# A change to a kernel

A Trainium2 kernel in Tile for eight cores. Each change is traced through the code before it is run; then its result is given, and at the end why.

## The inputs

From the reference program:

~~~python
kernel_name = 'mk_seq_postln_d1_jaxref_r4_8f288c'
_drawn_inputs = setup_float32
def setup_float32(seed: int=0):
    np.random.seed(seed)
    _w = jnp.asarray
    def _L0_attn_setup():
        import jax, jax.numpy as jnp
        import numpy as np
        B, T, D = (8, 1024, 256)
        def _ssm_scan(a_bc, bx):
            def combine(e1, e2):
                a1, u1 = e1
                a2, u2 = e2
                return (a1 * a2, a2 * u1 + u2)
            _, y = jax.lax.associative_scan(combine, (a_bc, bx), axis=1)
            return y
        key = jax.random.key(0)
        k_x, k_a, k_b, k_w, k_bo = jax.random.split(key, 5)
        x = jax.random.normal(k_x, (B, T, D), dtype=jnp.float32)
        a = jax.random.normal(k_a, (D,), dtype=jnp.float32) * 0.5
        b = jax.random.normal(k_b, (D,), dtype=jnp.float32)
        w_out = jax.random.normal(k_w, (D, D), dtype=jnp.float32) * (1.0 / np.sqrt(D))
        b_out = jax.random.normal(k_bo, (D,), dtype=jnp.float32) * 0.01
        return {'x': x, 'a': a, 'b': b, 'w_out': w_out, 'b_out': b_out}
    _L0_attn_in = _L0_attn_setup()
    def _L0_ffn_setup():
        import jax, jax.numpy as jnp
        import numpy as np
        N_EXPERTS = 8
        TOP_K = 2
        key = jax.random.key(0)
        k1, k2, k3, k4 = jax.random.split(key, 4)
        B, T, C, H, E = (2, 512, 256, 1024, N_EXPERTS)
        x = jax.random.normal(k1, (B, T, C), dtype=jnp.float32)
        router_w = jax.random.normal(k2, (E, C), dtype=jnp.float32) * 0.02
        w1 = jax.random.normal(k3, (E, C, H), dtype=jnp.float32) * (1.0 / np.sqrt(C))
        w2 = jax.random.normal(k4, (E, H, C), dtype=jnp.float32) * (1.0 / np.sqrt(H))
        return {'x': x, 'router_w': router_w, 'w1': w1, 'w2': w2}
    _L0_ffn_in = _L0_ffn_setup()
    _d = {'L0_attn_x': _L0_attn_in['x'], 'L0_attn_a': _L0_attn_in['a'], 'L0_attn_b': _L0_attn_in['b'], 'L0_attn_w_out': _L0_attn_in['w_out'], 'L0_attn_b_out': _L0_attn_in['b_out'], 'L0_ffn_router_w': _L0_ffn_in['router_w'], 'L0_ffn_w1': _L0_ffn_in['w1'], 'L0_ffn_w2': _L0_ffn_in['w2']}
    _x0 = _d['L0_attn_x']
    _d['L0_attn_x'] = jax.random.normal(jax.random.fold_in(jax.random.key(0), 1), (8, 512, 256), dtype=_x0.dtype)
    del _x0
    return _d
def setup_float32(seed=0):
    import zlib
    import numpy as np
    out = dict(_drawn_inputs(seed))
    spreads = {}
    factors = {}
    for name, (base, spread) in spreads.items():
        noise = np.random.default_rng([zlib.crc32(name.encode()), seed]).standard_normal(out[name].shape)
        drawn = base * np.exp(spread * noise) if base else spread * noise
        out[name] = jnp.asarray(drawn.astype(out[name].dtype))
    for name, factor in factors.items():
        out[name] = (out[name] * factor).astype(out[name].dtype)
    return out
def setup_inputs():
    return {k: jnp.asarray(v).astype(jnp.bfloat16) for k, v in setup_float32(0).items()}
~~~

## The kernel

This version passes the check below. Lines that stand in the diff are not repeated here, as marked.

~~~python
from concourse import mybir
import concourse.bass as bass
from concourse.dve_ops import TENSOR_SCALAR_MUL_SAT
from concourse.libnrt import PhysicalAddress, get_dma_mask_from_physical, physical_to_logical_core_id
AF = mybir.ActivationFunctionType
ALU = mybir.AluOpType
AX = mybir.AxisListType
ET = mybir.EngineType
BF = mybir.dt.bfloat16
F32 = mybir.dt.float32
# ... lines 11 to 16 stand in the diff
    for p in range(128):
        if physical_to_logical_core_id(p, arm.node_id_4) == logical:
            return p
    raise ValueError("no such core")
def kernel(tc, ins, outs):
    nc = tc.nc
    out = outs[0]
    x, a, b = ins["L0_attn_x"], ins["L0_attn_a"], ins["L0_attn_b"]
# ... lines 25 to 33 stand in the diff
        rr = cp.tile([8, 256], BF, name="rr")
        bor = cp.tile([1, 256], BF, name="bor")
        w1t = [cp.tile([128, 2, 1024], BF, name=f"w1_{e}") for e in range(8)]
        w2t = [cp.tile([128, 8, 256], BF, name=f"w2_{e}") for e in range(8)]
# ... lines 38 to 191 stand in the diff
                th = sp.tile([128, 2], F32, name=f"th{h}", tag="th")
                nc.scalar.activation(th[:], d[:], AF.Tanh, scale=0.5)
# ... lines 194 to 240 stand in the diff
                hT[h, e] = ht
                for hh in range(2):
                    t = ph.tile([128, 4, 256], F32, name=f"h{h}{e}{hh}", tag="h")
                    for q in range(4):
                        k = 128 * (4 * hh + q)
                        for dc in range(2):
                            nc.tensor.matmul(t[:, q, :].shape_from_register(shp[h][e]), w1t[e][:, dc, k:k + 128],
                                             xc[h, e][:, dc, :].shape_from_register(shp[h][e]),
                                             start=dc == 0, stop=dc == 1)
                    nc.scalar.activation(ht[:, 4 * hh:4 * hh + 4, :].shape_from_register(sha[h][e]),
                                         t[:].shape_from_register(sha[h][e]), AF.Gelu)
            def mm2(h, e):
                y = py.tile([128, 2, 256], F32, name=f"y{h}{e}", tag="y")
                for dc in range(2):
                    for hc in range(8):
                        nc.tensor.matmul(y[:, dc, :].shape_from_register(shp[h][e]),
                                         w2t[e][:, hc, 128 * dc:128 * dc + 128],
                                         hT[h, e][:, hc, :].shape_from_register(shp[h][e]),
                                         start=hc == 0, stop=hc == 7)
                with tc.tile_critical(name=f"ye{h}{e}", done={(sem, 1): [y, yT[h]]}):
                    nc.vector.custom_op(
# ... lines 262 to 308 stand in the diff
                    base = arm.logical - rank
                    dst = PhysicalAddress.from_phys(phys_of(arm, base), node_id=arm.node_id_4)
                    if rank != 0:
                        m = get_dma_mask_from_physical(arm.pa.phys, dst.phys)
                        for i in (2 * h, 2 * h + 1):
                            cc.remote_dma(ev[i][:, rank - 1, :], mine[i][:], remote_sem=cc.sems[i], pid=dst.pnc,
                                          routing_id=dst.rid, dma_engine_mask=m)
                    else:
                        cc.wait_entry_barrier(synchronizes=[e[:] for e in ev[2 * h:2 * h + 2]])
                        for i in (2 * h, 2 * h + 1):
                            tot = sum(bin(get_dma_mask_from_physical(phys_of(arm, base + r), dst.phys)).count("1")
                                      for r in range(1, 8))
# ... lines 321 to 342 stand in the diff
                    f()
                if i + 1 < len(seq):
                    mm1(*seq[i + 1])
# ... lines 346 to 348 stand in the diff
~~~

## The check

Each version is built for the chip and then run in the instruction-level simulator with its race detector on. The run must end, and the outputs must be finite and agree with the reference within bounds. A version can fail by a data race, a semaphore race, a deadlock, NaN or inf, wrong values, a read of memory that it has not written, or a refusal by the build. The simulator fills memory that was never written with NaN and refuses most reads of bytes that still belong to an earlier tile. Tile gives a tile its slot at its first write; tiles of one tag take their slots in the order in which the code first writes them, while other ready work may be reordered; a deadlock over slots is found when the kernel is built.

## Change 1, to the kernel above

~~~diff
--- before.py
+++ after.py
@@ -11,6 +11,7 @@
 I32 = mybir.dt.int32
 U32 = mybir.dt.uint32
 FMAX = 3.3895e38
+from contextlib import ExitStack
 def input_shard_spec():
     return {"L0_attn_x": (("core_a", "core_b", "hbm"), None, None)}
 def phys_of(arm, logical):
@@ -25,9 +26,8 @@
     w_out, b_out, rw = ins["L0_attn_w_out"], ins["L0_attn_b_out"], ins["L0_ffn_router_w"]
     w1, w2 = ins["L0_ffn_w1"], ins["L0_ffn_w2"]
     with tc.sbuf_pool(name="c", bufs=1) as cp, tc.sbuf_pool(name="s", bufs=2) as sp, \
-            tc.psum_pool(name="ph", bufs=2) as ph, tc.psum_pool(name="py", bufs=1) as py, \
-            tc.psum_pool(name="pm", bufs=3) as pm:
-        nc.scalar.preload_act_table(AF.Gelu)
+            tc.psum_pool(name="py", bufs=1) as py, tc.psum_pool(name="pm", bufs=3) as pm:
+        pst = ExitStack()
         abr = cp.tile([6, 128], BF, name="abr")
         xn = cp.tile([128, 4, 256], BF, name="xn")
         wo = cp.tile([128, 2, 256], BF, name="wo")
@@ -38,154 +38,146 @@
         xv = x[0].rearrange("(c p) d -> p c d", p=128)
         nc.sync.dma_start(out=xn[:, 0:2, :], in_=xv[:, 0:2, :])
         nc.scalar.dma_start(out=abr[0:2, :], in_=a.rearrange("(c p) -> c p", p=128))
+        nc.sync.dma_start(out=wo[:], in_=w_out.rearrange("(c p) e -> p c e", p=128))
         nc.scalar.dma_start(out=abr[2:4, :], in_=b.rearrange("(c p) -> c p", p=128))
         nc.scalar.dma_start(out=abr[4:6, :], in_=b_out.rearrange("(c p) -> c p", p=128))
-        nc.sync.dma_start(out=wo[:], in_=w_out.rearrange("(c p) e -> p c e", p=128))
         nc.sync.dma_start(out=rr[:], in_=rw[:, :])
+        nc.sync.dma_start(out=bor[:], in_=b_out.rearrange("(o d) -> o d", o=1))
         nc.sync.dma_start(out=xn[:, 2:4, :], in_=xv[:, 2:4, :])
-        nc.sync.dma_start(out=bor[:], in_=b_out.rearrange("(o d) -> o d", o=1))
         for e in range(8):
             nc.sync.dma_start(out=w1t[e][:], in_=w1[e].rearrange("(c p) h -> p c h", p=128))
             nc.sync.dma_start(out=w2t[e][:], in_=w2[e].rearrange("(c p) h -> p c h", p=128))
+        nc.scalar.preload_act_table(AF.Gelu)
         ones = cp.tile([128, 128], BF, name="ones")
         ident = cp.tile([128, 128], BF, name="ident")
         tri = cp.tile([128, 128], BF, name="tri")
         iota8 = cp.tile([128, 8], F32, name="iota8")
         iot = cp.tile([128, 512], BF, name="iot")
-        ones8 = cp.tile([128, 8], F32, name="ones8")
-        mhalf = cp.tile([128, 4], F32, name="mhalf")
+        m256 = cp.tile([1, 8], BF, name="m256")
+        cmin = cp.tile([1, 2, 8], F32, name="cmin")
+        mhalf = cp.tile([128, 1], F32, name="mhalf")
         nc.vector.memset(ones[:], 1.0)
-        nc.vector.memset(ones8[:], 1.0)
         nc.vector.memset(mhalf[:], -0.5)
+        nc.vector.memset(m256[:], -256.0)
+        nc.vector.memset(cmin[:, 0, :], 1.0)
+        nc.vector.memset(cmin[:, 1, :], 0.0)
         nc.gpsimd.affine_select(ident[:], ones[:], pattern=[[1, 128]], base=0, channel_multiplier=-1,
                                 compare_op=ALU.is_equal, fill=0.0)
         nc.gpsimd.affine_select(tri[:], ones[:], pattern=[[1, 128]], base=0, channel_multiplier=-1,
                                 compare_op=ALU.is_ge, fill=0.0)
         nc.gpsimd.iota(iota8[:], pattern=[[1, 8]], base=0, channel_multiplier=0,
                        allow_small_or_imprecise_dtypes=True)
-        nc.gpsimd.iota(iot[:], pattern=[[1, 512]], base=-256, channel_multiplier=0,
+        nc.gpsimd.iota(iot[:], pattern=[[1, 512]], base=-255, channel_multiplier=0,
                        allow_small_or_imprecise_dtypes=True)
         yT = [cp.tile([128, 2, 768], BF, name=f"yT{h}") for h in range(2)]
-        cnt = [cp.tile([1, 16], I32, name=f"cnt{h}") for h in range(2)]
+        xg = [cp.tile([128, 2, 768], BF, name=f"xg{h}") for h in range(2)]
+        for h in range(2):
+            nc.gpsimd.memset(xg[h][:, :, 512:513], 0.0)
+        cnt = [cp.tile([1, 2, 8], I32, name=f"cnt{h}") for h in range(2)]
         mine = [cp.tile([128, 256], BF, name=f"mine{c}") for c in range(4)]
         ev = [cp.tile([128, 7, 256], BF, name=f"ev{c}") for c in range(4)]
         sem = tc.alloc_semaphore("dyn", fresh=True)
         with tc.collective(replica_groups=[list(range(8))], shared_outs=[e[:] for e in ev], sems=4) as cc, \
                 tc.manual_schedule(engines={ET.PE, ET.Activation, ET.DVE}):
-            tp = pm.tile([128, 6], BF, name="tpab", tag="m")
-            nc.tensor.transpose(tp[:], abr[:], ident[0:6, 0:6])
             col = cp.tile([128, 6], F32, name="col")
-            nc.vector.tensor_copy(col[:], tp[:])
             ah = cp.tile([128, 2], F32, name="ah")
-            nc.scalar.activation(ah[:], col[:, 0:2], AF.Tanh)
             bobc = cp.tile([128, 2, 128], BF, name="bobc")
-            for dc in range(2):
-                nc.vector.tensor_scalar(bobc[:, dc, :], ones[:], col[:, 4 + dc:5 + dc], None, ALU.mult)
             Wb = cp.tile([128, 2, 256], BF, name="Wb")
             rT = cp.tile([128, 2, 8], BF, name="rT")
             Rn = cp.tile([128, 8], F32, name="Rn")
             WRb = cp.tile([128, 2, 8], F32, name="WRb")
-            xT, z, zb, x1b = [None] * 4, [None] * 4, [None] * 4, [None] * 4
+            xT, xps, z, zb, x1b, sps = ([None] * 4 for _ in range(6))
             mv = cp.tile([128, 4, 2], F32, name="mv")
-            ve = cp.tile([128, 4], F32, name="ve")
             rstd = cp.tile([128, 4], F32, name="rstd")
             nmr = cp.tile([128, 4], F32, name="nmr")
             lg = cp.tile([128, 4, 8], F32, name="lg")
             m8 = cp.tile([128, 4, 8], F32, name="m8")
             ix = cp.tile([128, 4, 8], U32, name="ix")
-            def prep_w():
-                t = pm.tile([128, 2, 8], BF, name="tr", tag="m")
-                for ec in range(2):
-                    nc.tensor.transpose(t[:, ec, :], rr[:, 128 * ec:128 * ec + 128], ident[0:8, 0:8])
-                nc.vector.tensor_copy(rT[:], t[:])
-                t = pm.tile([128, 2, 256], BF, name="tw", tag="m")
-                for dc in range(2):
-                    for ec in range(2):
-                        nc.tensor.transpose(t[:, dc, 128 * ec:128 * ec + 128], wo[:, ec, 128 * dc:128 * dc + 128], ident[:])
-                for dc in range(2):
-                    nc.scalar.activation(Wb[:, dc, :], t[:, dc, :], AF.Identity, scale=col[:, 2 + dc:3 + dc])
-                t = pm.tile([128, 3, 8], F32, name="twr", tag="m")
-                for dc in range(2):
-                    for ec in range(2):
-                        nc.tensor.matmul(t[:, dc, :], wo[:, ec, 128 * dc:128 * dc + 128], rT[:, ec, :], start=ec == 0, stop=ec == 1)
-                for ec in range(2):
-                    nc.tensor.matmul(t[:, 2, :], ones[:], rT[:, ec, :], start=ec == 0, stop=ec == 1)
-                for dc in range(2):
-                    nc.vector.tensor_scalar(WRb[:, dc, :], t[:, dc, :], col[:, 2 + dc:3 + dc], None, ALU.mult)
-                nc.vector.tensor_scalar(Rn[:], t[:, 2, :], -1.0, None, ALU.mult)
-            def front_t(c):
-                t = pm.tile([128, 2, 128], BF, name=f"tx{c}", tag="m")
+            Pk, wk, xc, nreg, oreg, dg = {}, {}, {}, {}, {}, {}
+            def warm(pool, n):
+                t = pool.tile([128, 128], F32, name=nc.get_next_instruction_name().replace("-", "_"), tag="m")
+                for _ in range(n):
+                    nc.tensor.matmul(t[:], ones[:], ones[:], start=True, stop=True)
+            def front_t(c, pool):
+                t = pool.tile([128, 2, 128], BF, name=f"tx{c}", tag="m")
                 for dc in range(2):
                     nc.tensor.transpose(t[:, dc, :], xn[:, c, 128 * dc:128 * dc + 128], ident[:])
+                xps[c] = t
                 xT[c] = cp.tile([128, 2, 128], BF, name=f"xT{c}")
                 nc.scalar.copy(xT[c][:], t[:])
-            def front_s(c):
+            def front_s(c, direct):
                 z[c] = cp.tile([128, 2, 128], F32, name=f"z{c}")
+                src = xps[c] if direct else xT[c]
                 for dc in range(2):
                     init = 0.0 if c == 0 else z[c - 1][:, dc, 127:128]
                     nc.vector.tensor_tensor_scan(z[c][:, dc, :], ah[:, dc:dc + 1].to_broadcast([128, 128]),
-                                                 xT[c][:, dc, :], init, ALU.mult, ALU.add)
+                                                 src[:, dc, :], init, ALU.mult, ALU.add)
+            def front_z(c):
                 zb[c] = cp.tile([128, 2, 128], BF, name=f"zb{c}")
                 nc.scalar.copy(zb[c][:], z[c][:])
-            def front_b(c):
-                t = pm.tile([128, 264], F32, name=f"sl{c}", tag="m")
-                s = t[:, 0:256]
+            def front_m(c, pool):
+                t = pool.tile([128, 264], F32, name=f"sl{c}", tag="m")
+                s, l = t[:, 0:256], t[:, 256:264]
+                for dc in range(2):
+                    nc.tensor.matmul(l, xT[c][:, dc, :], rT[:, dc, :], start=dc == 0, stop=False)
+                for dc in range(2):
+                    nc.tensor.matmul(l, bobc[:, dc, :], rT[:, dc, :], start=False, stop=False)
+                for dc in range(2):
+                    nc.tensor.matmul(l, z[c][:, dc, :], WRb[:, dc, :], start=False, stop=dc == 1)
                 nc.tensor.matmul(s, ident[:], xn[:, c, :], start=True, stop=False)
                 nc.tensor.matmul(s, ones[0:1, :], bor[:], start=False, stop=False)
                 for dc in range(2):
                     nc.tensor.matmul(s, zb[c][:, dc, :], Wb[:, dc, :], start=False, stop=dc == 1)
-                l = t[:, 256:264]
-                for dc in range(2):
-                    nc.tensor.matmul(l, xT[c][:, dc, :], rT[:, dc, :], start=dc == 0, stop=False)
-                for dc in range(2):
-                    nc.tensor.matmul(l, bobc[:, dc, :], rT[:, dc, :], start=False, stop=False)
-                for dc in range(2):
-                    nc.tensor.matmul(l, z[c][:, dc, :], WRb[:, dc, :], start=False, stop=dc == 1)
+                sps[c] = t
+            def rsq(mvt, rs, nm, c):
+                nc.gpsimd.scalar_tensor_tensor(rs[:, c:c + 1], mvt[:, c, 1:2], 1e-5, mhalf[:], ALU.add, ALU.pow)
+                nc.gpsimd.tensor_scalar(nm[:, c:c + 1], mvt[:, c, 0:1], rs[:, c:c + 1], -1.0, ALU.mult, ALU.mult)
+            def front_l(c):
+                t = sps[c]
+                s, l = t[:, 0:256], t[:, 256:264]
                 st = sp.tile([128, 6], F32, name=f"st{c}", tag="st")
                 nc.vector.bn_stats(st[:], s)
                 nc.vector.bn_aggr(mv[:, c, :], st[:])
-                nc.gpsimd.tensor_scalar(ve[:, c:c + 1], mv[:, c, 1:2], 1e-5, None, ALU.add)
-                nc.gpsimd.tensor_tensor(rstd[:, c:c + 1], ve[:, c:c + 1], mhalf[:, 0:1], ALU.pow)
-                nc.gpsimd.tensor_scalar(nmr[:, c:c + 1], mv[:, c, 0:1], rstd[:, c:c + 1], -1.0, ALU.mult, ALU.mult)
+                rsq(mv, rstd, nmr, c)
                 nc.vector.scalar_tensor_tensor(lg[:, c, :], Rn[:], mv[:, c, 0:1], l, ALU.mult, ALU.add)
                 nc.vector.max(m8[:, c, :], lg[:, c, :])
                 nc.vector.max_index(ix[:, c, :], m8[:, c, :], lg[:, c, :])
                 x1b[c] = cp.tile([128, 256], BF, name=f"x1b{c}")
                 nc.scalar.activation(x1b[c][:], s, AF.Identity, bias=nmr[:, c:c + 1], scale=rstd[:, c:c + 1])
-            Pk, wk, xc, nreg, oreg, dg = {}, {}, {}, {}, {}, {}
-            def route(h):
+            def route(h, pool):
                 c0 = 2 * h
-                ixf = sp.tile([128, 2, 2], F32, name=f"ixf{h}", tag="ixf")
-                nc.vector.tensor_copy(ixf[:], ix[:, c0:c0 + 2, 0:2])
+                i8 = iota8[:].unsqueeze(1).unsqueeze(1).to_broadcast([128, 2, 2, 8])
+                ib = ix[:, c0:c0 + 2, 0:2].unsqueeze(3).to_broadcast([128, 2, 2, 8])
                 oh = sp.tile([128, 2, 2, 8], BF, name=f"oh{h}", tag="oh")
-                nc.vector.tensor_tensor(oh[:], iota8[:].unsqueeze(1).unsqueeze(1).to_broadcast([128, 2, 2, 8]),
-                                        ixf[:].unsqueeze(3).to_broadcast([128, 2, 2, 8]), ALU.is_equal)
-                sel = sp.tile([128, 2, 8], BF, name=f"sel{h}", tag="sel")
-                nc.vector.tensor_tensor(sel[:], oh[:, :, 0, :], oh[:, :, 1, :], ALU.add)
-                t = pm.tile([128, 3, 8], F32, name=f"cum{h}", tag="m")
-                nc.tensor.matmul(t[:, 0, :], tri[:], sel[:, 0, :], start=True, stop=True)
-                nc.tensor.matmul(t[:, 1, :], tri[:], sel[:, 1, :], start=True, stop=False)
-                nc.tensor.matmul(t[:, 1, :], ones[:], sel[:, 0, :], start=False, stop=True)
-                nc.tensor.matmul(t[:, 2, :], ones[:], sel[:, 0, :], start=True, stop=False)
-                nc.tensor.matmul(t[:, 2, :], ones[:], sel[:, 1, :], start=False, stop=True)
-                inc = sp.tile([128, 8], F32, name=f"inc{h}", tag="inc")
-                nc.vector.tensor_tensor_scan(inc[:], ones8[:], t[:, 2, :], 0.0, ALU.mult, ALU.add)
-                off = sp.tile([128, 8], F32, name=f"off{h}", tag="off")
-                nc.vector.scalar_tensor_tensor(off[:], inc[:], -257.0, t[:, 2, :], ALU.add, ALU.subtract)
-                po = sp.tile([128, 2, 8], F32, name=f"po{h}", tag="po")
-                nc.vector.tensor_tensor(po[:], t[:, 0:2, :], off[:].unsqueeze(1).to_broadcast([128, 2, 8]), ALU.add)
+                gt = sp.tile([128, 2, 2, 8], BF, name=f"gt{h}", tag="gt")
+                nc.vector.tensor_tensor(oh[:], i8, ib, ALU.is_equal)
+                nc.vector.tensor_tensor(gt[:], i8, ib, ALU.is_gt)
+                t = pool.tile([128, 4, 8], F32, name=f"cum{h}", tag="m")
+                mm = nc.tensor.matmul
+                jk = [(j, k) for j in range(2) for k in range(2)]
+                for q in range(2):
+                    mm(t[:, q, :], ones[0:1, :], m256[:], start=True, stop=False)
+                    for j, k in jk:
+                        if j <= q:
+                            mm(t[:, q, :], tri[:] if j == q else ones[:], oh[:, j, k, :], start=False, stop=False)
+                    for j, k in jk:
+                        mm(t[:, q, :], ones[:], gt[:, j, k, :], start=False, stop=(j, k) == (1, 1))
+                for j, k in jk:
+                    mm(t[:, 2, :], ones[:], oh[:, j, k, :], start=(j, k) == (0, 0), stop=(j, k) == (1, 1))
+                for j, k in jk:
+                    mm(t[:, 3, :], ones[:], gt[:, j, k, :], start=(j, k) == (0, 0), stop=(j, k) == (1, 1))
                 pr = sp.tile([128, 2, 2, 8], F32, name=f"pr{h}", tag="pr")
-                nc.vector.tensor_tensor(pr[:], oh[:], po[:].unsqueeze(2).to_broadcast([128, 2, 2, 8]), ALU.mult)
+                nc.vector.tensor_tensor(pr[:], oh[:], t[:, 0:2, :].unsqueeze(2).to_broadcast([128, 2, 2, 8]), ALU.mult)
                 pos = sp.tile([128, 2, 2], F32, name=f"pos{h}", tag="pos")
                 nc.vector.tensor_reduce(pos[:], pr[:], AX.X, ALU.add)
-                nc.vector.tensor_scalar(cnt[h][0:1, 0:8], t[0:1, 2, :], 1.0, None, ALU.max)
-                nc.vector.tensor_scalar(cnt[h][0:1, 8:16], off[0:1, :], 257.0, None, ALU.add)
+                nc.vector.tensor_tensor(cnt[h][:], t[0:1, 2:4, :], cmin[:], ALU.max)
                 for j in range(2):
-                    p1 = cp.tile([128, 512], BF, name=f"P1_{h}{j}")
-                    p2 = cp.tile([128, 512], BF, name=f"P2_{h}{j}")
-                    nc.vector.tensor_scalar(p1[:], iot[:], pos[:, j, 0:1], None, ALU.is_equal)
-                    nc.vector.tensor_scalar(p2[:], iot[:], pos[:, j, 1:2], None, ALU.is_equal)
-                    Pk[h, j] = (p1, p2)
+                    for k in range(2):
+                        p = cp.tile([128, 512], BF, name=f"P{h}{j}{k}")
+                        nc.vector.tensor_scalar(p[:], iot[:], pos[:, j, k:k + 1], None, ALU.is_equal)
+                        Pk[h, j, k] = p
+            def weights(h):
+                c0 = 2 * h
                 d = sp.tile([128, 2], F32, name=f"d{h}", tag="d")
                 nc.gpsimd.tensor_tensor(d[:], m8[:, c0:c0 + 2, 0], m8[:, c0:c0 + 2, 1], ALU.subtract)
                 nc.gpsimd.tensor_tensor(d[:], d[:], rstd[:, c0:c0 + 2], ALU.mult)
@@ -194,47 +186,48 @@
                 w = cp.tile([128, 2, 2], F32, name=f"wk{h}")
                 nc.gpsimd.tensor_scalar(w[:, :, 0], th[:], 0.5, 0.5, ALU.mult, ALU.add)
                 nc.gpsimd.tensor_scalar(w[:, :, 1], th[:], -0.5, 0.5, ALU.mult, ALU.add)
-                wk[h] = w
                 for j in range(2):
-                    for i in range(2):
-                        g = cp.tile([128, 128], BF, name=f"dg{h}{j}{i}")
-                        nc.gpsimd.tensor_scalar(g[:], ident[:], w[:, j, i:i + 1], None, ALU.mult)
-                        dg[h, j, i] = g
+                    for k in range(2):
+                        g = cp.tile([128, 128], BF, name=f"dg{h}{j}{k}")
+                        nc.gpsimd.tensor_scalar(g[:], ident[:], w[:, j, k:k + 1], None, ALU.mult)
+                        dg[h, j, k] = g
             shp = {h: [nc.tensor.shape_register(8 * h + e) for e in range(8)] for h in range(2)}
             sha = {h: [nc.scalar.shape_register(8 * h + e) for e in range(8)] for h in range(2)}
             shv = {h: [nc.vector.shape_register(16 * h + e) for e in range(16)] for h in range(2)}
             def dispatch(h):
-                ps = []
-                for dc in range(2):
-                    t = ph.tile([128, 1024], F32, name=f"xp{h}{dc}", tag="h")
+                for dc in range(2):
+                    t = pm.tile([128, 512], F32, name=f"xp{h}{dc}", tag="m")
                     for j in range(2):
-                        for i in range(2):
-                            nc.tensor.matmul(t[:, 0:512], x1b[2 * h + j][:, 128 * dc:128 * dc + 128], Pk[h, j][i][:],
-                                             start=j + i == 0, stop=j + i == 2)
-                    nc.vector.memset(t[:, 512:513], 0.0)
-                    ps.append(t)
-                _, v = nc.values_load_multi_w_load_instructions(
-                    cnt[h][0:1, 0:16], engines=[ET.PE, ET.Activation, ET.DVE], min_val=0, max_val=512,
-                    skip_runtime_bounds_check_because="counts and offsets of 512 slots, computed in range")
-                n, off = v[:8], v[8:]
+                        for k in range(2):
+                            nc.tensor.matmul(t[:], x1b[2 * h + j][:, 128 * dc:128 * dc + 128], Pk[h, j, k][:],
+                                             start=j + k == 0, stop=j + k == 2)
+                    if dc == 0:
+                        nc.scalar.copy(xg[h][:, dc, 0:512], t[:])
+                    else:
+                        nc.vector.tensor_copy(xg[h][:, dc, 0:512], t[:])
+            def loads(h):
+                kw = dict(min_val=0, max_val=512,
+                          skip_runtime_bounds_check_because="counts and offsets of 512 slots, computed in range")
+                _, n = nc.values_load_multi_w_load_instructions(
+                    cnt[h][0:1, 0, :], engines=[ET.PE, ET.Activation, ET.DVE], **kw)
+                _, off = nc.values_load_multi_w_load_instructions(cnt[h][0:1, 1, :], engines=[ET.DVE], **kw)
                 nreg[h], oreg[h] = n, off
                 for g in range(0, 8, 4):
-                    nc.vector.move_shape(shv[h][g:g + 4], [[(1, n[e]), (1, 1), (1, 1), (1, 1)] for e in range(g, g + 4)])
-                    nc.tensor.move_shape(shp[h][g:g + 4], [[(1, n[e]), (1, 1), (1, 1), (1, 1)] for e in range(g, g + 4)])
-                    nc.scalar.move_shape(sha[h][g:g + 4], [[(1, n[e]), (256, 4), (1, 1), (1, 1)] for e in range(g, g + 4)])
+                    r = range(g, g + 4)
+                    nc.tensor.move_shape(shp[h][g:g + 4], [[(1, n[e]), (1, 1), (1, 1), (1, 1)] for e in r])
+                    nc.scalar.move_shape(sha[h][g:g + 4], [[(1, n[e]), (256, 4), (1, 1), (1, 1)] for e in r])
+                    nc.vector.move_shape(shv[h][g:g + 4], [[(1, n[e]), (256, 2), (1, 1), (1, 1)] for e in r])
+                    nc.vector.move_shape(shv[h][8 + g:12 + g], [[(1, n[e]), (768, 2), (1, 1), (1, 1)] for e in r])
+            def cells(h):
                 for e in range(8):
                     xc[h, e] = cp.tile([128, 2, 256], BF, name=f"xc{h}{e}")
-                with tc.tile_critical(name=f"xe{h}", done={(sem, e + 1): [xc[h, e]] + (ps if e == 7 else []) for e in range(8)}):
+                with tc.tile_critical(name=f"xe{h}", done={(sem, e + 1): [xc[h, e]] + ([xg[h]] if e == 7 else [])
+                                                           for e in range(8)}):
                     for e in range(8):
-                        for dc in range(2):
-                            i = nc.vector.custom_op(
-                                TENSOR_SCALAR_MUL_SAT, out=xc[h, e][:, dc, :].shape_from_register(shv[h][e]),
-                                in0=ps[dc][:, bass.ds(off[e], 256)].shape_from_register(shv[h][e]),
-                                s0=1.0, s1=1.0, imm2=FMAX)
-                        i.then_inc(sem, 1)
-                for g in range(0, 8, 4):
-                    nc.vector.move_shape(shv[h][g:g + 4], [[(1, n[e]), (256, 2), (1, 1), (1, 1)] for e in range(g, g + 4)])
-                    nc.vector.move_shape(shv[h][8 + g:12 + g], [[(1, n[e]), (768, 2), (1, 1), (1, 1)] for e in range(g, g + 4)])
+                        nc.vector.custom_op(
+                            TENSOR_SCALAR_MUL_SAT, out=xc[h, e][:].shape_from_register(shv[h][e]),
+                            in0=xg[h][:, :, bass.ds(oreg[h][e], 256)].shape_from_register(shv[h][8 + e]),
+                            s0=1.0, s1=1.0, imm2=FMAX).then_inc(sem, 1)
             hT = {}
             def mm1(h, e):
                 ht = sp.tile([128, 8, 256], BF, name=f"hT{h}{e}", tag="hT", bufs=3)
@@ -262,47 +255,43 @@
                         TENSOR_SCALAR_MUL_SAT, out=yT[h][:, :, bass.ds(oreg[h][e], 256)].shape_from_register(shv[h][8 + e]),
                         in0=y[:].shape_from_register(shv[h][e]), s0=1.0, s1=1.0, imm2=FMAX).then_inc(sem, 1)
             PT = {}
-            def ptr(h):
-                PT[h] = cp.tile([128, 2, 4, 128], BF, name=f"PT{h}")
-                for j in range(2):
-                    t = pm.tile([128, 4, 128], F32, name=f"pt{h}{j}", tag="m")
-                    for k in range(4):
-                        for i in range(2):
-                            nc.tensor.matmul(t[:, k, :], Pk[h, j][i][:, 128 * k:128 * k + 128], dg[h, j, i][:],
-                                             start=i == 0, stop=i == 1)
-                    nc.vector.tensor_copy(PT[h][:, j], t[:])
+            def ptr(h, j):
+                if j == 0:
+                    PT[h] = cp.tile([128, 2, 4, 128], BF, name=f"PT{h}")
+                t = pm.tile([128, 4, 128], F32, name=f"pt{h}{j}", tag="m")
+                for k in range(4):
+                    for i in range(2):
+                        nc.tensor.matmul(t[:, k, :], Pk[h, j, i][:, 128 * k:128 * k + 128], dg[h, j, i][:],
+                                         start=i == 0, stop=i == 1)
+                nc.vector.tensor_copy(PT[h][:, j], t[:])
             mv2 = cp.tile([128, 4, 2], F32, name="mv2")
-            ve2 = cp.tile([128, 4], F32, name="ve2")
             rs2 = cp.tile([128, 4], F32, name="rs2")
             nm2 = cp.tile([128, 4], F32, name="nm2")
             def combine(h):
                 ys = []
-                for k in range(4):
-                    t = pm.tile([128, 256], BF, name=f"yt{h}{k}", tag="m")
-                    for dc in range(2):
-                        nc.tensor.transpose(t[:, 128 * dc:128 * dc + 128], yT[h][:, dc, 128 * k:128 * k + 128], ident[:])
-                    y = cp.tile([128, 256], BF, name=f"ys{h}{k}")
-                    if k % 2 == 0:
+                for k in range(0, 4, 2):
+                    t = pm.tile([128, 2, 256], BF, name=f"yt{h}{k}", tag="m")
+                    for q in range(2):
+                        for dc in range(2):
+                            nc.tensor.transpose(t[:, q, 128 * dc:128 * dc + 128],
+                                                yT[h][:, dc, 128 * (k + q):128 * (k + q) + 128], ident[:])
+                    y = cp.tile([128, 2, 256], BF, name=f"ys{h}{k}")
+                    if k == 0:
                         nc.vector.tensor_copy(y[:], t[:])
                     else:
                         nc.scalar.copy(y[:], t[:])
-                    ys.append(y)
+                    ys += [y[:, 0, :], y[:, 1, :]]
                 for j in range(2):
                     c = 2 * h + j
                     o = pm.tile([128, 256], F32, name=f"o{c}", tag="m")
                     nc.tensor.matmul(o[:], ident[:], x1b[c][:], start=True, stop=False)
                     for k in range(4):
-                        nc.tensor.matmul(o[:], PT[h][:, j, k, :], ys[k][:], start=False, stop=k == 3)
+                        nc.tensor.matmul(o[:], PT[h][:, j, k, :], ys[k], start=False, stop=k == 3)
                     st = sp.tile([128, 6], F32, name=f"st2{c}", tag="st")
                     nc.vector.bn_stats(st[:], o[:])
                     nc.vector.bn_aggr(mv2[:, c, :], st[:])
-                    nc.gpsimd.tensor_scalar(ve2[:, c:c + 1], mv2[:, c, 1:2], 1e-5, None, ALU.add)
-                    nc.gpsimd.tensor_tensor(rs2[:, c:c + 1], ve2[:, c:c + 1], mhalf[:, 0:1], ALU.pow)
-                    if j == 0:
-                        nc.vector.tensor_scalar(mine[c][:], o[:], mv2[:, c, 0:1], rs2[:, c:c + 1], ALU.subtract, ALU.mult)
-                    else:
-                        nc.gpsimd.tensor_scalar(nm2[:, c:c + 1], mv2[:, c, 0:1], rs2[:, c:c + 1], -1.0, ALU.mult, ALU.mult)
-                        nc.scalar.activation(mine[c][:], o[:], AF.Identity, bias=nm2[:, c:c + 1], scale=rs2[:, c:c + 1])
+                    rsq(mv2, rs2, nm2, c)
+                    nc.scalar.activation(mine[c][:], o[:], AF.Identity, bias=nm2[:, c:c + 1], scale=rs2[:, c:c + 1])
             def send(h):
                 for arm in tc.SwitchCoreId([ET.Pool, ET.SP], n=256):
                     rank = arm.logical % 8
@@ -321,22 +310,64 @@
                             nc.sync.dma_start(out=out[0, 128 * i:128 * i + 128, :], in_=mine[i][:])
                             cc.wait_inc(cc.sems[i], tot, acquire=[ev[i][:]])
                             nc.sync.dma_start(out=out[1:8, 128 * i:128 * i + 128, :].rearrange("b p d -> p b d"), in_=ev[i][:])
-            front_t(0)
-            front_t(1)
-            front_s(0)
-            prep_w()
-            front_s(1)
-            front_b(0)
-            front_t(2)
-            front_b(1)
-            front_t(3)
-            route(0)
+            with tc.psum_pool(name="pf", bufs=4) as pf:
+                warm(pm, 34)
+                tp = pm.tile([128, 6], BF, name="tpab", tag="m")
+                nc.tensor.transpose(tp[:], abr[:], ident[0:6, 0:6])
+                nc.vector.tensor_copy(col[:], tp[:])
+                nc.scalar.activation(ah[:], col[:, 0:2], AF.Tanh)
+                for dc in range(2):
+                    nc.gpsimd.tensor_scalar(bobc[:, dc, :], ones[:], col[:, 4 + dc:5 + dc], None, ALU.mult)
+                front_t(0, pf)
+                front_t(1, pf)
+                front_s(0, True)
+                t = pf.tile([128, 2, 8], BF, name="tr", tag="m")
+                for ec in range(2):
+                    nc.tensor.transpose(t[:, ec, :], rr[:, 128 * ec:128 * ec + 128], ident[0:8, 0:8])
+                nc.vector.tensor_copy(rT[:], t[:])
+                t = pf.tile([128, 2, 256], BF, name="tw", tag="m")
+                for dc in range(2):
+                    for ec in range(2):
+                        nc.tensor.transpose(t[:, dc, 128 * ec:128 * ec + 128], wo[:, ec, 128 * dc:128 * dc + 128], ident[:])
+                front_z(0)
+                for dc in range(2):
+                    nc.scalar.activation(Wb[:, dc, :], t[:, dc, :], AF.Identity, scale=col[:, 2 + dc:3 + dc])
+                t = pm.tile([128, 3, 8], F32, name="twr", tag="m")
+                for dc in range(2):
+                    for ec in range(2):
+                        nc.tensor.matmul(t[:, dc, :], wo[:, ec, 128 * dc:128 * dc + 128], rT[:, ec, :], start=ec == 0, stop=ec == 1)
+                for ec in range(2):
+                    nc.tensor.matmul(t[:, 2, :], ones[:], rT[:, ec, :], start=ec == 0, stop=ec == 1)
+                for dc in range(2):
+                    nc.vector.tensor_scalar(WRb[:, dc, :], t[:, dc, :], col[:, 2 + dc:3 + dc], None, ALU.mult)
+                nc.vector.tensor_scalar(Rn[:], t[:, 2, :], -1.0, None, ALU.mult)
+                front_s(1, True)
+                front_z(1)
+                front_m(0, pm)
+                front_m(1, pm)
+                front_t(2, pf)
+                front_t(3, pf)
+                front_l(0)
+                front_l(1)
+                warm(pf, 16)
+                route(0, pf)
+                warm(pf, 6)
+            ph = pst.enter_context(tc.psum_pool(name="ph", bufs=2))
             dispatch(0)
-            seq = [(0, 0), (0, 1), (0, 2), (0, 3), (0, 4), (1, 0), (0, 5), (0, 6), (1, 1), (1, 2), (0, 7)] + \
-                [(1, e) for e in range(3, 8)]
-            side = {0: [lambda: front_s(2)], 1: [lambda: front_s(3), lambda: front_b(2)], 2: [lambda: front_b(3)],
-                    3: [lambda: route(1), lambda: dispatch(1)], 7: [lambda: ptr(0)], 9: [lambda: ptr(1)],
-                    11: [lambda: combine(0), lambda: send(0)]}
+            front_s(2, False)
+            front_s(3, False)
+            front_z(2)
+            front_z(3)
+            loads(0)
+            front_m(2, pm)
+            cells(0)
+            weights(0)
+            seq = [(0, 0), (0, 1), (0, 2), (0, 3), (1, 0), (0, 4), (1, 1), (1, 2), (0, 5), (1, 3), (0, 6), (1, 4),
+                   (1, 5), (0, 7), (1, 6), (1, 7)]
+            side = {0: [lambda: front_l(2), lambda: front_m(3, pm), lambda: front_l(3), lambda: route(1, pm)],
+                    1: [lambda: dispatch(1), lambda: loads(1), lambda: cells(1), lambda: weights(1)],
+                    5: [lambda: ptr(0, 0)], 6: [lambda: ptr(0, 1)], 8: [lambda: ptr(1, 0)], 9: [lambda: ptr(1, 1)],
+                    14: [lambda: combine(0), lambda: send(0)]}
             mm1(*seq[0])
             for i, (h, e) in enumerate(seq):
                 for f in side.get(i, []):
@@ -346,3 +377,4 @@
                 mm2(h, e)
             combine(1)
             send(1)
+            pst.close()
~~~

### Trace

1. Inventory, in diff order.
 - Pools: `ph` becomes an ExitStack pool opened later; `py` and `pm` stay.
 - DMA order of `wo`, `bor` and `xn` moves; `preload_act_table` moves.
 - Constants: `m256`, `cmin`, `mhalf` [128,1], `iot` base -255; `ones8` goes. New `xg` [128,2,768] BF with a column-512 memset; `cnt` becomes [1,2,8].
 - Front: `warm` is added; `front_b` splits into `front_m` and `front_l`; `front_s` may read PSUM; `rsq` runs on Pool.
 - `route` gets offsets from `gt` matmuls. `dispatch`, `loads` and `cells` split, with `xg` between. `ptr` is per j.
 - `combine` pairs its transposes. A `pf` pool of 4 is added, `seq` and `side` change, and `pst.close()` ends the body.

2. PSUM space. `py`: [128,2,256] F32 = 2048 B, 1 bank. `pm`: 3 banks. `pf`: 4 tiles of at most one bank. That is 8 of 8. After `pf` closes, `ph` takes 2 x 4096 B = 4 banks: again 8. `pst.close()` comes before `pm` closes, so nesting is last in, first out. SBUF gains 6 KiB for `xg`, small.

3. Slots of `pf` under the fixed PE, ACT and DVE order. Writes in order: tx0, tx1, tr, tw, tx2, tx3, warm16, cum0, warm6. tx2, tx3, warm16 and cum0 need the slots that tx0, tx1, tr and tw leave. The readers of tx0 are the ACT copy and scan 0, both earlier in program. Those of tx1 are the ACT copy and scan 1, which comes before `front_m(0)`, also earlier. tr is read by the rT copy, tw by the two Wb activations. warm6 can take the slot of tx2, read only by the ACT copy, because `front_s(2, False)` reads `xT`. Does anything read `xps[2]` later? No line does. No slot cycle.

4. Slots of `pm`: warm34, tpab, twr, sl0, sl1, xp00, xp01, sl2, sl3, cum1, xp10, xp11, pt00 and so on. sl0 follows warm34 (no reader), sl1 follows tpab, xp00 follows twr, xp01 follows sl0, whose last readers are in `front_l(0)`. sl2 follows sl1 (`front_l(1)`); sl3 follows xp00 (ACT copy); cum1 follows xp01 (DVE copy); xp10 follows sl2, read by `front_l(2)`, first in side 0; xp11 follows sl3. In `combine(0)` the later tiles yt00, yt02, o0, o1 each have earlier consumers. Every release precedes its claimant in program order.

5. In-order engine cycles. PE: tr, tw, then twr needs rT; DVE is col, scan 0, rT, WRb, Rn, scan 1. Scan 0 needs `ah` and tx0 from earlier PE work. ACT: ah, xT0, xT1, zb0, Wb, zb1. `front_m(0)` needs zb0, bobc (Pool) and WRb, all earlier. `front_m(2)` after `loads(0)` needs z2 and zb2, issued before it; `loads(0)` needs `cnt` from `route(0)`. No wait points forward.

6. Can two engines collide in a bank? `front_s(0, True)` reads tx0 on DVE while `nc.scalar.copy(xT[c][:], t[:])` reads it on ACT. The Trainium skill's PSUM page counts read against read as a collision too. Both are accesses to one tile, and Tile's bank tracking orders any two engines on the same bank of a tensor. In `front_l` the ACT read of `s` and DVE reads of `l` are ordered the same way.

7. Accumulation bits in `front_m`. `l` starts at dc=0, runs six matmuls and ends; then `s` starts with `start=True`, clearing bits of the whole bank but no data. The groups do not interleave, so `l` survives. In `route`, q=0 finishes before q=1 starts; columns 2 and 3 follow likewise.

8. Slot arithmetic. For q=0: -256 + tri over both choices of j=0 + all `gt`. `gt` is 1 where e exceeds the chosen index, so its sum is the number of entries for lower experts, the exclusive offset. pos = -256 + off + rank, rank from 1. `iot[s] = -255 + s`, so s = off + rank - 1. With off=0, rank=1: pos -255, slot 0. Last: off + rank = 512 gives 256, slot 511. q=1 adds `ones` over j=0. All values lie in -255..256, exact in BF. The earlier -256 base and -257 constant give the same slot.

9. Counts: `t[0:1, 2:4, :]` against `cmin` rows 1 and 0 gives counts of at least 1 and offsets of at least 0. One PSUM input only. The loads read row 0 on three engines and row 1 on DVE, where alone `oreg` is used.

10. Cells. Shapes: out (1,n),(256,2) on `xc` [128,2,256]; in (1,n),(768,2) on `xg` rows of 768. Both name 2n elements. Could an unwritten `xg` byte be read? off + count is at most 512 for a filled expert; an empty trailing one has off 512, n 1, reading column 512, memset on Pool. Columns 0:512 are written for dc 0 by ACT and dc 1 by DVE. off + 256 is at most 768. BF starts at odd columns are 2-byte aligned, which the skill's SBUF page allows. The same registers serve `mm2`: y has step 256, `yT` step 768.

11. Does the critical order the ACT write of `xg` before its DVE read? The read is of tile `xg[h]`, which Tile tracks on entry; `done` names it at count 8. Eight ops each increment once, matching counts e+1.

12. Sequence. h=0 appears as 0..7 ascending, h=1 too; 16 entries. Ascending order matters since an empty expert's single garbage column is overwritten by the next. `mm1(1,0)` is issued at i=3, after side 1 made `xc[1,*]`. `ptr(0,*)` at 5 and 6 follow `weights(0)`. `ptr(1,*)` at 8 and 9 follow `weights(1)`. `combine(0)` at 14 follows `mm2(0,7)` at 13. All 512 columns of `yT` are written by then.

13. Operands new to an engine. Pool: `scalar_tensor_tensor` with add then pow gives (var + 1e-5)^-0.5, all SBUF; `bobc` reads SBUF `ones` and `col`. The Trainium skill does not say which fused ops Pool takes, so some build risk stays. `tensor_tensor` compares F32 `iota8` with U32 `ix`, converted to fp32; three free dims 2,2,8 fit. `pr` has one PSUM input.

14. `warm` writes tiles nobody reads, from `ones`, memset earlier. `combine`'s `yt` is 1024 B, and `ys` holds four views in order k=0..3.

15. Weighing: no fault is certain. The riskiest access is the dynamic read `xg[h][:, :, bass.ds(oreg[h][e], 256)]`, closed by `nc.gpsimd.memset(xg[h][:, :, 512:513], 0.0)` together with both `dispatch` copies. The residual is the fused Pool operation at build. The version is expected to pass.

Verdict before the run: it passes the check (chance of passing: 83 in 100).

### Result

The version was refused by the build.

~~~text
ValueError: I-327: Engine Pool is invalid for TensorScalarPtr instruction. Must be DVE. A scalar_tensor_tensor runs only on the Vector engine (DVE), and the compiler refuses the program. Use nc.vector.scalar_tensor_tensor
~~~

## Trying a fix

Steps 5 and 15 do not settle it, but step 13 named this build risk. I-327 refuses Pool for TensorScalarPtr: `rsq` issues `nc.gpsimd.scalar_tensor_tensor`, which only DVE takes. The repair must supply the same power with forms Pool already ran.

~~~diff
--- before.py
+++ after.py
@@ -131,5 +131,6 @@
                 sps[c] = t
             def rsq(mvt, rs, nm, c):
-                nc.gpsimd.scalar_tensor_tensor(rs[:, c:c + 1], mvt[:, c, 1:2], 1e-5, mhalf[:], ALU.add, ALU.pow)
+                nc.gpsimd.tensor_scalar(rs[:, c:c + 1], mvt[:, c, 1:2], 1e-5, None, ALU.add)
+                nc.gpsimd.tensor_tensor(rs[:, c:c + 1], rs[:, c:c + 1], mhalf[:], ALU.pow)
                 nc.gpsimd.tensor_scalar(nm[:, c:c + 1], mvt[:, c, 0:1], rs[:, c:c + 1], -1.0, ALU.mult, ALU.mult)
             def front_l(c):
~~~

Both Pool forms stand in the passing kernel: `tensor_scalar` with one add, and `tensor_tensor` with `ALU.pow` against a [128,1] view. The power now rewrites its own column, as the subtraction and product on `d` already do, so no tile is added and Tile orders the pair. `rsq` serves `front_l` and `combine`, so one edit closes both. The remaining risk is a second fault that the build refusal hid, in the new schedule or the U32 compare. Chance of passing: 76 in 100.

The patched version passed the check.

The run confirms that both Pool forms build and that nothing else the check looks for was wrong behind the refusal; the patched version was not run on a chip. The patch cures the fault. It gives up the fusion of add and power into one instruction, and keeps the shared `rsq` and the dropped `ve` and `ve2` tiles. The printed code shows no other place to mend. Of the two operations on `d`, only the product rewrites its own input; the subtraction reads `m8` and writes `d`.

## Why change 1 failed

The rule that decides the case comes from the message: a `scalar_tensor_tensor` runs only on the Vector engine. Operands, slots and order have no bearing on it.

Before the change, (var + 1e-5)^-0.5 was also computed on Pool, but in two instructions: a `tensor_scalar` add into `ve`, then a `tensor_tensor` with `ALU.pow`. The `scalar_tensor_tensor` lines that wrote `lg` and `off` were on `nc.vector`.

On a chip. The build refuses this version, so no program exists and nothing reaches a chip.

The trace in hindsight. Step 13 went wrong. It reached the exact line and worked out that it "gives (var + 1e-5)^-0.5, all SBUF", but it tested memory and arithmetic and left engine legality open as "some build risk". Step 15 then passed the version over that residual.

The printed diff held a strong hint. The removed lines split this very computation into `nc.gpsimd.tensor_scalar` and `nc.gpsimd.tensor_tensor`, while the removed `scalar_tensor_tensor` line for `off` and the kept one for `lg` use `nc.vector`. No printed line of the passing kernel puts that operation on Pool. The hint does not prove the rule, but it should have ranked the refusal first. The patched version returns to those two Pool operations, in place on `rs[:, c:c + 1]`, and passes.

Step 3 holds: scan 1, `front_s(1, True)`, is issued before `front_m(0)`, and tx3's write comes later still.

To carry over. When a change adds a `scalar_tensor_tensor` or moves one to another engine, check the engine the operation may run on before its operands: the build accepts it only on the Vector engine.
